# Layer 0: the adjacency range check on the Scalar engine, regrouped from one pass per unit to one pass per half unit

A Trainium2 kernel in raw Bass, reviewed for correctness before it was run.

## The reference

~~~python
import numpy as np
import jax
import jax.numpy as jnp
def _softmax(x, axis=-1):
    return jax.nn.softmax(x, axis=axis)
def _gelu(x):
    return jax.nn.gelu(x, approximate=True)
def _silu(x):
    return jax.nn.silu(x)
def _sigmoid(x):
    return jax.nn.sigmoid(x)
def _layernorm(x, axis=-1, eps=1e-05):
    m = jnp.mean(x, axis=axis, keepdims=True)
    v = jnp.var(x, axis=axis, keepdims=True)
    return (x - m) / jnp.sqrt(v + eps)
def _scatter_add(tgt, idx, src, axis=0):
    return tgt.at[idx].add(src)
def _segment_sum(src, seg, n):
    return jax.ops.segment_sum(src, seg, n)
kernel_name = 'mk_adj_resnorm_d2_adj_r2_1db261'
def setup_inputs(seed: int=0):
    np.random.seed(seed)
    _w = jnp.asarray
    def _rec_inputs():
        import jax
        import jax.numpy as jnp
        _gk = jax.random.key(seed)
        x = -9.806e-05 + 1 * jax.random.normal(jax.random.fold_in(_gk, 1), (4096, 64), jnp.float32)
        _a = jax.random.bernoulli(jax.random.fold_in(_gk, 2), 0.00390625, (4096, 4096))
        _a = jnp.logical_or(_a, jnp.swapaxes(_a, -1, -2))
        _a = jnp.logical_or(_a, jnp.eye(4096, dtype=bool))
        adj = _a.astype(jnp.int32)
        return (x, adj)
    x, adj = _rec_inputs()
    def _L0_gnn_setup():
        import jax, jax.numpy as jnp
        import numpy as np
        N = 4096
        F_IN = 64
        F_OUT = 64
        NEG_SLOPE = 0.01
        MASK_FILL = -1000000000000.0
        key = jax.random.key(seed)
        k1, k2, k3, k4 = jax.random.split(key, 4)
        x = jax.random.normal(k1, (N, F_IN), dtype=jnp.float32)
        adj_matrix = jax.random.randint(k2, (N, N), 0, 2, dtype=jnp.int32)
        W = jax.random.normal(k3, (F_IN, F_OUT), dtype=jnp.float32) * (1.0 / np.sqrt(F_IN))
        a = jax.random.normal(k4, (2 * F_IN, 1), dtype=jnp.float32) * (1.0 / np.sqrt(2 * F_IN))
        return {'x': x, 'adj_matrix': adj_matrix, 'W': W, 'a': a}
    _L0_gnn_all = _L0_gnn_setup()
    _L0_gnn_in = {k: v for k, v in _L0_gnn_all.items() if k in ('W', 'a')}
    del _L0_gnn_all
    def _L1_gnn_setup():
        import jax, jax.numpy as jnp
        import numpy as np
        N = 1024
        ATOM_D = 64
        H = 8
        NB = 8
        D = ATOM_D * H
        NEG_SLOPE = 0.2
        key = jax.random.key(seed)
        ks = jax.random.split(key, 12)
        inp = {'atom_embeddings': jax.random.normal(ks[0], (N, ATOM_D), dtype=jnp.float32), 'edges': jax.random.randint(ks[1], (N, N), -1, NB, dtype=jnp.int32), 'Qw': jax.random.normal(ks[2], (ATOM_D, D), dtype=jnp.float32) / np.sqrt(ATOM_D), 'Qb': jnp.zeros((D,), dtype=jnp.float32), 'Kw': jax.random.normal(ks[3], (ATOM_D, D), dtype=jnp.float32) / np.sqrt(ATOM_D), 'Kb': jnp.zeros((D,), dtype=jnp.float32), 'Vw': jax.random.normal(ks[4], (ATOM_D, D), dtype=jnp.float32) / np.sqrt(ATOM_D), 'Vb': jnp.zeros((D,), dtype=jnp.float32), 'a': jax.random.normal(ks[5], (NB, 2 * D, H), dtype=jnp.float32) * np.sqrt(2.0 / (2 * D + H)) * 1.414, 'Pw': jax.random.normal(ks[6], (D, ATOM_D), dtype=jnp.float32) / np.sqrt(D), 'Pb': jnp.zeros((ATOM_D,), dtype=jnp.float32)}
        return inp
    _L1_gnn_all = _L1_gnn_setup()
    _L1_gnn_in = {k: v for k, v in _L1_gnn_all.items() if k in ('Qw', 'Qb', 'Kw', 'Kb', 'Vw', 'Vb', 'a', 'Pw', 'Pb')}
    del _L1_gnn_all
    return {'x': x, 'adj': adj, 'L0_gnn_W': _L0_gnn_in['W'], 'L0_gnn_a': _L0_gnn_in['a'], 'L1_gnn_Qw': _L1_gnn_in['Qw'], 'L1_gnn_Qb': _L1_gnn_in['Qb'], 'L1_gnn_Kw': _L1_gnn_in['Kw'], 'L1_gnn_Kb': _L1_gnn_in['Kb'], 'L1_gnn_Vw': _L1_gnn_in['Vw'], 'L1_gnn_Vb': _L1_gnn_in['Vb'], 'L1_gnn_a': _L1_gnn_in['a'], 'L1_gnn_Pw': _L1_gnn_in['Pw'], 'L1_gnn_Pb': _L1_gnn_in['Pb']}
def reference(x, adj, L0_gnn_W, L0_gnn_a, L1_gnn_Qw, L1_gnn_Qb, L1_gnn_Kw, L1_gnn_Kb, L1_gnn_Vw, L1_gnn_Vb, L1_gnn_a, L1_gnn_Pw, L1_gnn_Pb):
    import jax
    import jax.numpy as jnp
    def _L0_gnn_ref(x, adj_matrix, W, a):
        import jax, jax.numpy as jnp
        import numpy as np
        N = 4096
        F_IN = 64
        F_OUT = 64
        NEG_SLOPE = 0.01
        MASK_FILL = -1000000000000.0
        h = x @ W
        a1 = a[:F_OUT, 0]
        a2 = a[F_OUT:, 0]
        f1 = h @ a1
        f2 = h @ a2
        e = jax.nn.leaky_relu(f1[:, None] + f2[None, :], NEG_SLOPE)
        e = jnp.where(adj_matrix > 0, e, MASK_FILL)
        attention = jax.nn.softmax(e, axis=1)
        h_prime = attention @ h
        return jax.nn.elu(h_prime)
    def _L1_gnn_ref(atom_embeddings, edges, Qw, Qb, Kw, Kb, Vw, Vb, a, Pw, Pb):
        import jax, jax.numpy as jnp
        import numpy as np
        N = 1024
        ATOM_D = 64
        H = 8
        NB = 8
        D = ATOM_D * H
        NEG_SLOPE = 0.2
        n, d = atom_embeddings.shape
        nb, two_d, h = a.shape
        D_ = two_d // 2
        Q = atom_embeddings @ Qw + Qb
        K = atom_embeddings @ Kw + Kb
        V = atom_embeddings @ Vw + Vb
        A1 = a[:, :D_, :]
        A2 = a[:, D_:, :]
        S1 = jnp.einsum('id,kdh->ikh', Q, A1)
        S2 = jnp.einsum('jd,kdh->jkh', K, A2)
        kidx = jnp.clip(edges, 0, nb - 1)
        rows = jnp.arange(n)
        e = S1[rows[:, None], kidx] + S2[rows[None, :], kidx]
        valid = (edges >= 0)[..., None]
        e = jnp.where(valid, jax.nn.leaky_relu(e, negative_slope=NEG_SLOPE), 0.0)
        attn = jax.nn.softmax(e, axis=1)
        Vh = V.reshape(n, h, d)
        out = jnp.einsum('ijh,jhd->ihd', attn, Vh).reshape(n, h * d)
        return out @ Pw + Pb
    x = _layernorm(x + _L0_gnn_ref(x, adj, L0_gnn_W, L0_gnn_a), axis=-1)
    x = _layernorm(x + _L1_gnn_ref(x, adj, L1_gnn_Qw, L1_gnn_Qb, L1_gnn_Kw, L1_gnn_Kb, L1_gnn_Vw, L1_gnn_Vb, L1_gnn_a, L1_gnn_Pw, L1_gnn_Pb), axis=-1)
    return x
_drawn_inputs = setup_inputs
def setup_inputs(seed=0):
    import zlib
    import numpy as np
    out = dict(_drawn_inputs(seed))
    spreads = {'L1_gnn_Qb': (0.0, 0.8),
     'L1_gnn_Kb': (0.0, 0.8),
     'L1_gnn_Vb': (0.0, 0.1),
     'L1_gnn_Pb': (0.0, 0.1)}
    factors = {}
    for name, (base, spread) in spreads.items():
        noise = np.random.default_rng([zlib.crc32(name.encode()), seed]).standard_normal(out[name].shape)
        drawn = base * np.exp(spread * noise) if base else spread * noise
        out[name] = jnp.asarray(drawn.astype(out[name].dtype))
    for name, factor in factors.items():
        out[name] = (out[name] * factor).astype(out[name].dtype)
    return out
~~~

## The kernel before

This version passed the check below.

Parts that the change does not touch are left out, as marked.

~~~python
from contextlib import ExitStack
import concourse.bass as bass
from concourse import mybir
F32 = mybir.dt.float32
BF16 = mybir.dt.bfloat16
I8 = mybir.dt.int8
I32 = mybir.dt.int32
ALU = mybir.AluOpType
ACT = mybir.ActivationFunctionType
AX = mybir.AxisListType
P = 128
N = 4096
F = 64
NT = N // P
H = 8
TYPES = 8
KINDS = TYPES + 1
KH = KINDS * H
D1 = F * H
DC = D1 // P
SLOPE0 = 0.01
SLOPE1 = 0.2
EPS = 1e-5
LIMIT = 80.0
IB0 = 1024
IT0 = IB0 // P
UNIT = 512
UNITS = N // UNIT
HALF_J = 2
HALVES = 2 * UNITS
NB0 = N // IB0
RAW = 4
CAPPED = (1, 0)
CAP = 2.0 ** 120
BANK = 512
IB1 = 2048
NB1 = N // IB1
HG = 4
GROUPS = H // HG
VISITS = NB1 * GROUPS
PAIRS = HG // 2
UNROLL = 4
STEPS = NT // UNROLL
class Shared:
    pass
def gat_program(nc, x, xT, adj, w0, w0T, a12, qwT, qb, kwT, kb, vwT, vb, a_cat, pw, pb, out):
    ctx = ExitStack()
    g = Shared()
    g.ctx = ctx
    g.x, g.xT, g.adj, g.w0, g.w0T, g.a12, g.out = x, xT, adj, w0, w0T, a12, out
    g.qwT, g.qb, g.kwT, g.kb, g.vwT, g.vb, g.a_cat, g.pw, g.pb = qwT, qb, kwT, kb, vwT, vb, a_cat, pw, pb
    def dram(name, shape, dt):
        return nc.dram_tensor(name, shape, dt).ap()
    g.codes_dram = dram("codes_t", (N, N), I8)
    g.r0_dram = dram("r0_row", (NT, P), F32)
    g.r_dram = dram("r_rows", (KH, N), F32)
    g.c_dram = dram("c_rows", (KH, N), F32)
    g.acc_dram = dram("acc_t", (VISITS * KINDS, P, PAIRS, IB1), F32)
    with ctx:
        def sb(name, shape, dt, stack=ctx):
            return stack.enter_context(nc.sbuf_tensor(name, shape, dt))
        def sem(name):
            return ctx.enter_context(nc.semaphore(name))
        g.sb, g.sem = sb, sem
        g.ident = sb("ident", [P, P], F32)
        g.ident_b = sb("ident_b", [P, P], BF16)
        g.ones = sb("ones", [P, P], F32)
        g.neg_kind = sb("neg_kind", [P, KINDS], F32)
        g.minus_half = sb("minus_half", [P, 1], F32)
        g.g_fold = sb("g_fold", [P, 2 * KH], F32)
        g.vp_fold = sb("vp_fold", [P, H // 2, 2 * F + 2], F32)
        g.out_bias = sb("out_bias", [P, F], F32)
        g.general = sb("general", [1, 1], I32)
        g.x_sb = sb("x_sb", [P, NT, F], F32)
        g.u_all = sb("u0_all", [P, 2, N], F32)
        g.w0_twice = sb("w0_twice", [P, F], F32)
        g.den_rows = sb("den_rows", [P, 1], F32)
        g.hsum = sb("hsum", [P, F], F32)
        g.off_sum = sb("off_sum", [P, NB0 * UNITS], F32)
        with ExitStack() as first:
            g.tau0 = sb("tau0", [P, NT], F32, first)
            g.x0_w = sb("x0_w", [P, NT, F], F32, first)
            g.w0_rep = sb("w0_rep", [P, NT, 32], F32, first)
            g.r0_bc = sb("r0_bc", [P, N], F32, first)
            g.raw = sb("raw", [P, RAW, IT0, UNIT], I32, first)
            g.raw_loaded = [sem(f"raw_loaded{n}") for n in range(RAW)]
            prepare(nc, g)
            layer0(nc, g)
        g.x1 = sb("x1", [P, NT, F], F32)
        g.x1_one = sb("x1_one", [P, NT * F], F32)
        g.tau = sb("tau", [P, NT * KH], F32)
        g.w_exp = sb("w_exp", [P, NT * KH], F32)
        between(nc, g)
        layer1(nc, g)
        final(nc, g)
class Chain:
    def __init__(self, eng, semaphore):
        self.eng, self.semaphore, self.count = eng, semaphore, 0
    def __call__(self, instruction):
        self.count += 1
        instruction.then_inc(self.semaphore, 1)
        self.eng.wait_ge(self.semaphore, self.count)
def over_rows(ap, shape):
    return ap.unsqueeze(1).to_broadcast(shape)
def over_columns(ap, shape):
    return ap.unsqueeze(2).to_broadcast(shape)
def load_adj(sp, g, b, u):
    rows = g.adj[bass.ds(b * IB0, IB0), u * UNIT:(u + 1) * UNIT]
    sp.dma_start(g.raw[:, u % RAW, :, :], rows.rearrange("(t p) j -> p t j", p=P)).then_inc(g.raw_loaded[u % RAW], 16)
def either(eng, g, program):
    flag = eng.value_load(g.general[0:1, 0:1], min_val=0, max_val=1)
    with eng.If(flag != 0):
        program(KINDS)
    with eng.Else():
        program(2)
def prepare(nc, g):
    sem = g.sem
    tau0, x0_w, r0_bc = g.tau0, g.x0_w, g.r0_bc
    loaded, w_loaded = sem("inputs_loaded"), sem("weights_loaded")
    consts = sem("consts_ready")
    dve_step = sem("prep_dve_step")
    pe_wa, wa_copied = sem("pe_wa"), sem("wa_copied")
    pe_f, f_copied = sem("pe_f"), sem("f_copied")
    pe_fold, pe_maxT, max_row = sem("pe_fold"), sem("pe_maxT"), sem("max_row")
    pe_beta, expo_ready, exps_done = sem("pe_beta"), sem("expo_ready"), sem("exps_done")
    pe_rT, r_copied, r_stored, r_bcast = sem("pe_rT"), sem("r_copied"), sem("r_stored"), sem("r_bcast")
    fold_in, pe_xsum, xsum_copied, pe_hsum = sem("fold_in"), sem("pe_xsum"), sem("xsum_copied"), sem("pe_hsum")
    NP = H // 2
    with ExitStack() as local:
        xT_sb = g.sb("xT_sb", [F, N], F32, local)
        w0T_sb = g.sb("w0T_sb", [F, F], F32, local)
        a12_sb = g.sb("a12_sb", [F, 2], F32, local)
        wa = g.sb("wa", [F, 2], F32, local)
        f12 = g.sb("f12", [P, NT, 2], F32, local)
# ... lines 135 to 151 left out
        ps = [local.enter_context(nc.psum_tensor(f"prep_ps{i}", [P, BANK], F32)) for i in range(8)]
# ... lines 153 to 178 left out
        def _(pool):
# ... lines 180 to 185 left out
            pool.memset(g.ones[:], 1.0).then_inc(consts, 1)
            pool.memset(g.minus_half[:], -0.5).then_inc(consts, 1)
            for k in range(KINDS):
                code = k if k < TYPES else -1
                pool.memset(g.neg_kind[:, k:k + 1], float(-code)).then_inc(consts, 1)
        CONSTS = 6 + KINDS
        @block.scalar
# ... lines 193 to 201 left out
        def _(dve):
# ... lines 203 to 232 left out
            for s in range(2):
                cols = slice(s * F, (s + 1) * F - 1)
                nc.vector.tensor_tensor(qk_d[:, :, cols], qk_m[:, :, 0:F - 1],
                                        qk_m[:, :, F - 1:F].to_broadcast([P, 2 * DC, F - 1]),
# ... lines 237 to 248 left out
            for s in range(2):
                rows = slice(s * F, (s + 1) * F)
                step(nc.vector.tensor_copy(g.vp_fold[rows, :, s * F:(s + 1) * F],
                                           ps[3][rows, 0:NP * F].rearrange("p (q c) -> p q c", q=NP)))
                step(nc.vector.tensor_copy(
                    g.vp_fold[rows, :, 2 * F + s:2 * F + s + 1],
                    over_rows(g.ident[rows, (s + 1) * F - 1:(s + 1) * F], [F, NP, 1])))
            step(nc.vector.tensor_copy(g.out_bias[:], ps[4][:, 0:F]))
        @block.tensor
        def _(pe):
            pe.wait_ge(loaded, 16 * len(first_inputs))
            nc.tensor.matmul(ps[0][0:F, 0:2], w0T_sb[:], a12_sb[:], start=True, stop=True).then_inc(pe_wa, 1)
            pe.wait_ge(wa_copied, 1)
            for t in range(NT):
                last = nc.tensor.matmul(ps[1][:, 2 * t:2 * t + 2], xT_sb[:, t * P:(t + 1) * P], wa[:],
                                        start=True, stop=True)
            last.then_inc(pe_f, 1)
            pe.wait_ge(consts, CONSTS)
            pe.wait_ge(f_copied, 1)
            nc.tensor.transpose(ps[5][0:1, 0:P], f2_max[:], g.ident[:]).then_inc(pe_maxT, 1)
            pe.wait_ge(max_row, 1)
            nc.tensor.matmul(ps[5][:, P:P + 1], g.ones[0:1, :], beta1[:], start=True, stop=True).then_inc(pe_beta, 1)
            pe.wait_ge(exps_done, 1)
            nc.tensor.transpose(ps[0][0:NT, 128:256], r0[:], g.ident[:]).then_inc(pe_rT, 1)
            for t in range(NT):
                last = nc.tensor.matmul(ps[6][0:F, 0:P], g.x_sb[:, t, :], g.ones[:], start=(t == 0),
                                        stop=(t == NT - 1))
            last.then_inc(pe_xsum, 1)
            pe.wait_ge(xsum_copied, 1)
            nc.tensor.matmul(ps[7][:, 0:F], xsum[:], g.w0_twice[0:F, :], start=True, stop=True).then_inc(pe_hsum, 1)
            pe.wait_ge(w_loaded, 16 * len(weights))
            pe.wait_ge(fold_in, H + 5)
            for s in range(2):
                for d in range(DC):
                    nc.tensor.matmul(ps[2][:, s * TYPES * H:(s + 1) * TYPES * H], qk_d[:, s * DC + d, :],
                                     a_sb[:, s * DC + d, :], start=(d == 0), stop=(d == DC - 1))
            for h in range(H):
                rows = slice((h % 2) * F, (h % 2 + 1) * F)
                nc.tensor.matmul(ps[3][rows, (h // 2) * F:(h // 2 + 1) * F], vwT_d[:, h, :], pw_sb[:, h, :],
                                 start=True, stop=True)
            nc.tensor.matmul(ps[4][:, 0:F], g.ones[0:1, :], pb_sb[:], start=True, stop=False)
            for h in range(H):
                last = nc.tensor.matmul(ps[4][:, 0:F], vb_bc[:, h, :], pw_sb[:, h, :], start=False,
                                        stop=(h == H - 1))
            last.then_inc(pe_fold, 1)
def layer0(nc, g):
    sem = g.sem
    code_ready = sem("code_ready")
    squared = sem("squared")
    transposed = sem("transposed")
    dense_ready = sem("dense_ready")
    t_ready = sem("t0_ready")
    multiplied = sem("multiplied")
    codes_out = sem("codes_out")
    codes_stored = [sem(f"codes_stored{n}") for n in range(2)]
    cap_ready = sem("cap_ready")
    u_copied = sem("u_copied")
    CREDIT = 4
    T_CREDIT = 2 * HALF_J
    DENSE = 2 * HALF_J - sum(CAPPED)
    with ExitStack() as local:
        code = g.sb("code", [P, 2, IT0, UNIT], BF16, local)
        junk = g.sb("junk", [P, IT0 * UNIT], BF16, local)
        dense = g.sb("dense", [P, HALF_J, IB0], F32, local)
        t0 = g.sb("t0", [P, 2, HALF_J, IB0], F32, local)
        code_t = g.sb("code_t", [P, 2, HALF_J, IB0], I8, local)
        cap = g.sb("cap", [P, IB0], BF16, local)
        tp = local.enter_context(nc.psum_tensor("tp", [P, 2, HALF_J, IB0], BF16))
        u_ps = local.enter_context(nc.psum_tensor("u_ps", [P, 2, IB0], F32))
        block = local.enter_context(nc.Block())
        @block.sync
        def _(sp):
            def load_block(b, first):
                for u in range(first, UNITS):
                    sp.wait_ge(code_ready, b * UNITS + (u + 1 - RAW))
                    load_adj(sp, g, b, u)
            load_block(0, RAW)
            with sp.Fori(1, NB0) as b:
                load_block(b, 0)
        @block.vector
        def _(dve):
            dve.sem_inc(t_ready, T_CREDIT)
            def clip(b, u):
                unit = b * UNITS + u
                dve.wait_ge(g.raw_loaded[u % RAW], b * (16 * UNITS // RAW) + 16 * (u // RAW + 1))
                dve.wait_ge(squared, unit + 1)
                dve.wait_ge(transposed, 2 * unit + 2)
                nc.vector.tensor_scalar(code[:, u % 2, :, :].rearrange("p t j -> p (t j)"),
                                        g.raw[:, u % RAW, :, :].rearrange("p t j -> p (t j)"),
                                        float(TYPES - 1), -1.0, ALU.min, ALU.max).then_inc(code_ready, 1)
            def block_of_targets(b, last_block):
                for u in range(UNITS):
                    unit = b * UNITS + u
                    for n in range(2):
                        half = (b * UNITS + u) * 2 + n
                        row = g.r0_bc[:, bass.ds(b * IB0, IB0)]
                        by_code = HALF_J - CAPPED[n]
                        for a in range(by_code):
                            jt = (u * 2 + n) * HALF_J + a
                            dve.wait_ge(t_ready, half * HALF_J + (T_CREDIT - HALF_J + a + 1))
                            nc.vector.tensor_scalar(dense[:, a, :], row, g.tau0[:, jt:jt + 1], None,
                                                    ALU.max).then_inc(dense_ready, 1)
                        dve.wait_ge(codes_out, half + 1)
                        dve.wait_ge(multiplied, half + 1)
                        for a in range(by_code):
                            dve.wait_ge(dense_ready, unit * DENSE + n * (HALF_J - CAPPED[0]) + a + 1)
                            nc.vector.scalar_tensor_tensor(t0[:, n, a, :], code_t[:, n, a, :], 0.0, dense[:, a, :],
                                                           ALU.is_gt, ALU.mult).then_inc(t_ready, 1)
                        if CAPPED[n]:
                            jt = (u * 2 + n) * HALF_J + by_code
                            dve.wait_ge(cap_ready, unit + 1)
                            nc.vector.scalar_tensor_tensor(t0[:, n, by_code, :], row, g.tau0[:, jt:jt + 1], cap[:],
                                                           ALU.max, ALU.min).then_inc(t_ready, 1)
                        if n == 0 and u + 1 < UNITS:
                            clip(b, u + 1)
                        elif n == 0 and not last_block:
                            clip(b + 1, 0)
            clip(0, 0)
            with dve.Fori(0, NB0 - 1) as b:
                block_of_targets(b, False)
            block_of_targets(NB0 - 1, True)
        @block.scalar
        def _(act):
            act.sem_inc(squared, 2)
            for n in range(2):
                act.sem_inc(codes_stored[n], 16)
            with act.Fori(0, NB0) as b:
                for u in range(UNITS):
                    unit = b * UNITS + u
                    for n in range(2):
                        half = unit * 2 + n
                        act.wait_ge(transposed, half + 1 + CREDIT)
                        act.wait_ge(codes_stored[n], 16 * unit + 16)
                        act.wait_ge(t_ready, half * HALF_J + HALF_J)
                        nc.scalar.activation(code_t[:, n, :, :].rearrange("p a i -> p (a i)"),
                                             tp[:, n, :, :].rearrange("p a i -> p (a i)"),
                                             ACT.Copy).then_inc(codes_out, 1)
                        if CAPPED[n]:
                            nc.scalar.activation(cap[:], tp[:, n, HALF_J - 1, :], ACT.Relu,
                                                 scale=CAP).then_inc(cap_ready, 1)
                        if n == 1:
                            nc.scalar.activation(junk[:], code[:, u % 2, :, :].rearrange("p t j -> p (t j)"),
                                                 ACT.Square, bias=g.minus_half[:],
                                                 accum_out=g.off_sum[:, bass.ds(unit, 1)]).then_inc(squared, 1)
                        act.wait_ge(codes_out, half + 1)
                        rows = (u * 2 + n) * HALF_J * P
                        dst = g.codes_dram[rows:rows + HALF_J * P, bass.ds(b * IB0, IB0)]
                        act.dma_start(dst.rearrange("(a p) i -> p a i", p=P),
                                      code_t[:, n, :, :]).then_inc(codes_stored[n], 16)
                act.wait_ge(multiplied, b * HALVES + HALVES + 2)
                for s in range(2):
                    nc.scalar.activation(g.u_all[:, s, bass.ds(b * IB0, IB0)], u_ps[:, s, :],
                                         ACT.Copy).then_inc(u_copied, 1)
            for n in range(2):
                act.wait_ge(codes_stored[n], 16 * (NB0 * UNITS + 1))
        @block.tensor
        def _(pe):
            pe.sem_inc(transposed, CREDIT)
            pe.sem_inc(multiplied, 2)
            def transpose(b, u, n):
                half = (b * UNITS + u) * 2 + n
                if n == 0:
                    pe.wait_ge(code_ready, b * UNITS + u + 1)
                if not isinstance(half, int) or half >= 2:
                    pe.wait_ge(codes_out, half - 1)
                    if CAPPED[n]:
                        pe.wait_ge(cap_ready, b * UNITS + u)
                for a in range(HALF_J):
                    for t in range(IT0):
                        j = (n * HALF_J + a) * P
                        last = nc.tensor.transpose(tp[:, n, a, t * P:(t + 1) * P], code[:, u % 2, t, j:j + P],
                                                   g.ident_b[:])
                last.then_inc(transposed, 1)
            def add_numerators(b, u, n):
                half = (b * UNITS + u) * 2 + n
                if u == 0 and n == 0 and (not isinstance(b, int) or b >= 1):
                    pe.wait_ge(u_copied, 2 * b)
                pe.wait_ge(t_ready, half * HALF_J + (T_CREDIT + HALF_J))
                jt = (u * 2 + n) * HALF_J
                for c in range(0, IB0, BANK):
                    for a in range(HALF_J):
                        nc.tensor.matmul(u_ps[a * F:(a + 1) * F, 0, c:c + BANK], g.x0_w[:, jt + a, :],
                                         t0[:, n, a, c:c + BANK], start=(jt == 0), stop=(jt == NT - HALF_J))
            def add_denominators(b, u, n):
                jt = (u * 2 + n) * HALF_J
                for c in range(0, IB0, BANK):
                    for a in range(HALF_J):
                        r = (jt + a) % 4 * 32
                        last = nc.tensor.matmul(u_ps[r:r + 32, 1, c:c + BANK], g.w0_rep[:, jt + a, :],
                                                t0[:, n, a, c:c + BANK], start=(jt < 4), stop=(jt >= NT - 4))
                last.then_inc(multiplied, 1)
            order = [(u, n) for u in range(UNITS) for n in range(2)]
            def block_of_targets(b, last_block):
                for m, (u, n) in enumerate(order):
                    add_numerators(b, u, n)
                    if m + 2 < HALVES:
                        transpose(b, *order[m + 2])
                    elif not last_block:
                        transpose(b + 1, 0, n)
# ... lines 448 to 450 left out
            block_of_targets(0, False)
            with pe.Fori(1, NB0 - 1) as b:
                block_of_targets(b, False)
            block_of_targets(NB0 - 1, True)
def between(nc, g):
    sem = g.sem
# ... lines 457 to 467 left out
    TG = BANK // P
    BANKS = 7
    with ExitStack() as local:
        z = g.sb("z", [P, NT], F32, local)
        den = g.sb("den", [P, NT], F32, local)
        rec = g.sb("rec", [P, NT], F32, local)
        ha = g.sb("ha", [P, NT, F], F32, local)
        hb = g.sb("hb", [P, NT, F], F32, local)
        x1T = g.sb("x1T", [P, N // 2], F32, local)
        s12_all = g.sb("s12", [P, NT * 2 * KH], F32, local)
        b_max = g.sb("b_max", [P, KH], F32, local)
        beta_col = g.sb("beta_col", [KH, 1], F32, local)
        beta_d = g.sb("beta_d", [KH, KH], F32, local)
        beta_r = g.sb("beta_r", [P, KH], F32, local)
        e_r_all = g.sb("e_r", [P, NT * KH], F32, local)
        e_t_all = g.sb("e_t", [P, NT * KH], F32, local)
        e_c_all = g.sb("e_c", [P, NT * KH], F32, local)
        m_max = g.sb("m_max", [P, NT, H], F32, local)
        rowsT = g.sb("rowsT", [P, 2, N], F32, local)
        off_max = g.sb("off_max", [P, 1], F32, local)
        off_row = g.sb("off_row", [1, 1], F32, local)
        ps_all = local.enter_context(nc.psum_tensor("mid_ps", [P, 8, BANK], F32))
        ps = [ps_all[:, i, :] for i in range(8)]
        num_banks = NT * F // BANK
        num0 = ps_all[:, 0:num_banks, :].rearrange("p n (t c) -> p (n t) c", c=F)
        den0 = ps_all[:, num_banks, 0:NT]
        block = local.enter_context(nc.Block())
        x1_one = g.x1_one[:].rearrange("p (t c) -> p t c", c=F)
        def tables(kinds):
            wide = kinds * H
            def table(ap):
                return ap[:, 0:NT * wide].rearrange("p (t c) -> p t c", c=wide)
            s12 = s12_all[:, 0:NT * 2 * wide].rearrange("p (t s c) -> p t s c", s=2, c=wide)
            return wide, s12, table(e_r_all), table(e_t_all), table(e_c_all)
        def score_groups(wide):
            tiles = min(BANK // (2 * wide), 8)
            return [(odd, t, min(tiles, NT // 2 - t)) for t in range(0, NT // 2, tiles) for odd in range(2)]
        def row_groups(wide):
            tiles = 8 if 8 * wide <= P else 1
            return tiles, NT // (tiles * TG)
        @block.gpsimd
        def _(pool):
            pool.memset(x1_one[:, :, F - 1:F], 1.0).then_inc(ones_set, 1)
        @block.vector
        def _(dve):
            step = Chain(dve, dve_step)
            nc.vector.tensor_reduce(off_max[:], g.off_sum[:], AX.X, ALU.max).then_inc(flag_max, 1)
            dve.wait_ge(den_made, 1)
            step(nc.vector.tensor_scalar(z[:], den0, 0.0, None, ALU.is_equal))
            step(nc.vector.scalar_tensor_tensor(den[:], z[:], float(N), den0, ALU.mult, ALU.add))
            step(nc.vector.reciprocal(rec[:], den[:]))
            step(nc.vector.tensor_tensor(ha[:], over_rows(g.hsum[:], [P, NT, F]), over_columns(z[:], [P, NT, F]),
                                         ALU.mult))
            dve.wait_ge(num_made, 1)
            step(nc.vector.tensor_tensor(ha[:], ha[:], num0, ALU.add))
            nc.vector.tensor_tensor(ha[:], ha[:], over_columns(rec[:], [P, NT, F]), ALU.mult).then_inc(elu_in, 1)
            dve.wait_ge(elu_in, 1)
            step(nc.vector.tensor_reduce(off_row[:], ps[7][0:1, BANK - P:BANK], AX.X, ALU.max))
            quiet = float(IT0 * UNIT) / 4.0
            nc.vector.tensor_scalar(g.general[:], off_row[:], quiet, None, ALU.is_gt).then_inc(flag_row, 1)
            dve.wait_ge(elu_exp, 1)
            step(nc.vector.scalar_tensor_tensor(ha[:], ha[:], 0.0, g.x_sb[:], ALU.max, ALU.add))
            dve.wait_ge(elu_exp, 2)
            step(nc.vector.scalar_tensor_tensor(ha[:], hb[:], -1.0, ha[:], ALU.add, ALU.add))
            step(nc.vector.tensor_reduce(z[:], ha[:], AX.X, ALU.add))
            step(nc.vector.tensor_scalar(z[:], z[:], 1.0 / F, None, ALU.mult))
            nc.vector.tensor_tensor(ha[:], ha[:], over_columns(z[:], [P, NT, F]), ALU.subtract).then_inc(centered, 1)
            dve.wait_ge(squares, 1)
            step(nc.vector.tensor_reduce(den[:], hb[:], AX.X, ALU.add))
            nc.vector.tensor_scalar(den[:], den[:], 1.0 / F, EPS, ALU.mult, ALU.add).then_inc(var_ready, 1)
            dve.wait_ge(root, 1)
            step(nc.vector.reciprocal(rec[:], rec[:]))
            nc.vector.tensor_tensor(g.x1[:], ha[:], over_columns(rec[:], [P, NT, F]), ALU.mult).then_inc(x1_ready, 1)
            for n in range(NT // 2 // TG):
                dve.wait_ge(xT_made, n + 1)
                nc.vector.tensor_copy(x1T[:, n * BANK:(n + 1) * BANK], ps[n]).then_inc(xT_copied, 1)
            dve.wait_ge(flag_row, 1)
            def program(kinds):
                step = Chain(dve, tables_step)
                wide, s12, e_r, e_t, e_c = tables(kinds)
                by_parity = s12_all[:, 0:NT * 2 * wide].rearrange("p (t o c) -> p t o c", o=2, c=2 * wide)
                for n, (odd, first, m) in enumerate(score_groups(wide)):
                    dve.wait_ge(s_made, n + 1)
                    nc.vector.tensor_copy(by_parity[:, first:first + m, odd, :],
                                          ps[n % BANKS][:, 0:m * 2 * wide].rearrange("p (t c) -> p t c", t=m)
                                          ).then_inc(s_copied, 1)
                dve.wait_ge(s_copied, len(score_groups(wide)))
                nc.vector.tensor_reduce(b_max[:, 0:wide], s12[:, :, 1, :].rearrange("p t c -> p c t"), AX.X,
                                        ALU.max).then_inc(max_ready, 1)
                dve.wait_ge(max_made, 1)
                step(nc.vector.tensor_reduce(beta_col[0:wide, :], ps[7][0:wide, 0:P], AX.X, ALU.max))
                nc.vector.tensor_scalar(beta_d[0:wide, 0:wide], g.ident[0:wide, 0:wide], beta_col[0:wide, :], None,
                                        ALU.mult).then_inc(beta_diag, 1)
                dve.wait_ge(beta_made, 1)
                step(nc.vector.tensor_copy(beta_r[:, 0:wide], ps[7][:, P:P + wide]))
                shape = [P, NT, wide]
                step(nc.vector.tensor_tensor(e_r, s12[:, :, 0, :], over_rows(beta_r[:, 0:wide], shape), ALU.add))
                step(nc.vector.scalar_tensor_tensor(e_c, e_r, SLOPE1, e_r, ALU.mult, ALU.max))
                step(nc.vector.tensor_scalar(e_r, e_r, 1.0 - SLOPE1, LIMIT, ALU.mult, ALU.min))
                step(nc.vector.tensor_tensor(e_t, s12[:, :, 1, :], over_rows(beta_r[:, 0:wide], shape),
                                             ALU.subtract))
                nc.vector.tensor_scalar(e_t, e_t, -LIMIT, None, ALU.max).then_inc(expo_ready, 1)
                step(nc.vector.tensor_reduce(m_max[:], e_c.rearrange("p t (k h) -> p t h k", h=H), AX.X, ALU.max))
                for k in range(kinds):
                    cols = slice(k * H, (k + 1) * H)
                    step(nc.vector.tensor_tensor(e_c[:, :, cols], e_c[:, :, cols], m_max[:], ALU.subtract))
                step(nc.vector.tensor_scalar(s12[:, :, 0, :], e_r, 0.0, None, ALU.max))
                nc.vector.tensor_tensor(e_c, e_c, s12[:, :, 0, :], ALU.subtract).then_inc(expo_ready, 1)
                tiles, groups = row_groups(wide)
                for n in range(2 * groups):
                    s, m = divmod(n, groups)
                    dve.wait_ge(rows_made, n + 1)
                    nc.vector.tensor_copy(rowsT[0:tiles * wide, s, m * BANK:(m + 1) * BANK],
                                          ps[n % BANKS][0:tiles * wide, :]).then_inc(rows_copied, 1)
            either(dve, g, program)
        @block.scalar
        def _(act):
# ... lines 585 to 588 left out
            act.wait_ge(centered, 1)
            nc.scalar.activation(hb[:], ha[:], ACT.Square).then_inc(squares, 1)
            act.wait_ge(var_ready, 1)
            nc.scalar.activation(rec[:], den[:], ACT.Sqrt).then_inc(root, 1)
# ... lines 593 to 606 left out
        def _(pe):
# ... lines 608 to 626 left out
            def program(kinds):
# ... lines 628 to 630 left out
                for n, (odd, first, m) in enumerate(score_groups(wide)):
                    if n >= BANKS:
                        pe.wait_ge(s_copied, n - BANKS + 1)
                    half = slice(odd * F, (odd + 1) * F)
                    for t in range(m):
                        last = nc.tensor.matmul(ps[n % BANKS][:, t * 2 * wide:(t + 1) * 2 * wide],
                                                x1T[half, (first + t) * P:(first + t + 1) * P], folded[half, :, :],
                                                start=True, stop=True)
                    last.then_inc(s_made, 1)
# ... lines 640 to 671 left out
def layer1(nc, g):
# ... lines 673 to 684 left out
    T_CREDIT = UNROLL * HG
    P_CREDIT = UNROLL * PAIRS
    FACTORS_AT = 4
    with ExitStack() as local:
        rows = g.sb("rows", [P, HG, IB1], F32, local)
        factors = g.sb("factors", [P, PAIRS, IB1], F32, local)
        u_sb = g.sb("u1_sb", [P, PAIRS, IB1], F32, local)
# ... lines 692 to 697 left out
        u_ps = local.enter_context(nc.psum_tensor("u1_ps", [P, PAIRS, IB1], F32))
# ... lines 699 to 714 left out
        def _(sp):
            sp.sem_inc(sums_stored, 16)
            def program(kinds):
                def load_codes(v, s, number):
                    b = v // GROUPS
                    for n in range(UNROLL):
                        sp.wait_ge(mask_ready, number * UNROLL + n + 1)
                        src = g.codes_dram[bass.ds((s * UNROLL + n) * P, P), bass.ds(b * IB1, IB1)]
                        sp.dma_start(codes[:, n, :], src).then_inc(codes_loaded[n], 16)
                def store_sums(p):
                    sp.wait_ge(weighed, p * PAIRS + PAIRS)
                    dst = g.acc_dram[bass.ds(p, 1), :, :, :].rearrange("v p q i -> (v p) (q i)")
                    sp.dma_start(dst, u_sb[:].rearrange("p q i -> p (q i)")).then_inc(sums_stored, 16)
                def one_pass(v, k, p, first=False):
                    b, group = v // GROUPS, v % GROUPS
                    for h in range(HG):
                        sp.wait_ge(t_ready, p * (NT * HG) + (T_CREDIT - HG + h + 1))
                        src = g.r_dram[bass.ds(k * H + group * HG + h, 1), bass.ds(b * IB1, IB1)]
                        sp.dma_start(rows[:, h, :], src.to_broadcast([P, IB1])).then_inc(rows_loaded[h], 16)
                    with sp.Fori(1, FACTORS_AT) as s:
                        load_codes(v, s, p * STEPS + s)
                    if not first:
                        store_sums(p - 1)
                    for q in range(PAIRS):
                        for s in range(2):
                            src = g.c_dram[bass.ds(k * H + group * HG + (2 * q + s), 1), bass.ds(b * IB1, IB1)]
                            sp.dma_start(factors[s * F:(s + 1) * F, q, :],
                                         src.to_broadcast([F, IB1])).then_inc(factors_loaded, 16)
# ... lines 743 to 753 left out
        def _(act):
            act.sem_inc(mask_ready, UNROLL)
            def program(kinds):
                wide = kinds * H
                def set_kind(k, number):
                    nc.scalar.activation(kind[:], g.neg_kind[:, bass.ds(k, 1)], ACT.Copy).then_inc(kind_set, 1)
                    act.wait_ge(kind_set, number + 1)
                def make_masks(v, k, s, number):
                    for n in range(UNROLL):
# ... lines 763 to 766 left out
                        act.wait_ge(codes_loaded[n], 16 * number + 16)
                        nc.scalar.activation(off_kind[:, n % 2, :], codes[:, n, :], ACT.Square,
                                             bias=kind[:]).then_inc(mask_square, 1)
                        for h in range(HG):
                            col = (s * UNROLL + n) * wide + k * H + (v % GROUPS) * HG + h
                            last = nc.scalar.activation(x_w[:, n, h, :], g.x1_one[:, bass.ds((s * UNROLL + n) * F, F)],
                                                        ACT.Copy, scale=g.w_exp[:, bass.ds(col, 1)])
                        last.then_inc(w_ready, 1)
                        act.wait_ge(mask_square, tile + 1)
                        nc.scalar.activation(mask[:, n, :], off_kind[:, n % 2, :], ACT.Relu, bias=1.0,
                                             scale=-1.0).then_inc(mask_ready, 1)
                def one_pass(v, k, p):
# ... lines 779 to 789 left out
        def _(dve):
            dve.sem_inc(t_ready, T_CREDIT)
            def program(kinds):
                wide = kinds * H
                def one_pass(v, k, p):
                    def step(s, first):
                        for n in range(UNROLL):
                            tile = p * NT + s * UNROLL + n
                            dve.wait_ge(mask_ready, tile + 1 + UNROLL)
                            for h in range(HG):
# ... lines 800 to 805 left out
                                nc.vector.scalar_tensor_tensor(
                                    t1[:, q, h % 2, :], rows[:, h, :], g.tau[:, bass.ds(col, 1)], mask[:, n, :],
                                    ALU.max, ALU.mult).then_inc(t_ready, 1)
                    step(0, True)
# ... lines 810 to 820 left out
        def _(pe):
            pe.sem_inc(pairs_done, P_CREDIT)
            def program(kinds):
                def multiply(tile, p, n, first, last_tile):
# ... lines 825 to 845 left out
def final(nc, g):
# ... lines 847 to 853 left out
    ITC = 2
    CHUNKS = NT // ITC
    SLOTS = 2
    HP = H // 2
    WIDE = 256
    with ExitStack() as local:
# ... lines 860 to 867 left out
        ps = local.enter_context(nc.psum_tensor("fin_ps", [P, SLOTS, ITC * HP, WIDE], F32))
# ... lines 869 to 938 left out
        def _(act):
            act.wait_ge(centered, 1)
            nc.scalar.activation(sq[:], o[:], ACT.Square).then_inc(squares, 1)
            act.wait_ge(var_ready, 1)
            nc.scalar.activation(rec[:], var[:], ACT.Sqrt).then_inc(root, 1)
def kernel(**inputs):
# ... lines 945 to 961 left out
    args = {name: nc.dram_tensor(f"in_{name}", a.shape, mybir.dt.from_np(a.dtype), kind="ExternalInput").ap()
            for name, a in arrays.items()}
    out = nc.dram_tensor("out_nodes", (N, F), F32, kind="ExternalOutput").ap()
# ... lines 965 to 968 left out
~~~

## The change

The Scalar engine checks whether any clipped adjacency code lies outside {0, 1} by summing (code − 0.5)² over each unit. The change splits that sum in two, so each half of a unit squares four of the eight row tiles and the Scalar engine's load is more even across the halves. `off_sum` gets one column per half, `junk` shrinks to half its size, the `squared` counts double, and the `quiet` threshold is halved to match.

~~~diff
--- before.py
+++ after.py
@@ -75,9 +75,9 @@
         g.u_all = sb("u0_all", [P, 2, N], F32)
         g.w0_twice = sb("w0_twice", [P, F], F32)
         g.den_rows = sb("den_rows", [P, 1], F32)
         g.hsum = sb("hsum", [P, F], F32)
-        g.off_sum = sb("off_sum", [P, NB0 * UNITS], F32)
+        g.off_sum = sb("off_sum", [P, NB0 * HALVES], F32)
         with ExitStack() as first:
             g.tau0 = sb("tau0", [P, NT], F32, first)
             g.x0_w = sb("x0_w", [P, NT, F], F32, first)
             g.w0_rep = sb("w0_rep", [P, NT, 32], F32, first)
@@ -307,9 +307,9 @@
     T_CREDIT = 2 * HALF_J
     DENSE = 2 * HALF_J - sum(CAPPED)
     with ExitStack() as local:
         code = g.sb("code", [P, 2, IT0, UNIT], BF16, local)
-        junk = g.sb("junk", [P, IT0 * UNIT], BF16, local)
+        junk = g.sb("junk", [P, IT0 // 2 * UNIT], BF16, local)
         dense = g.sb("dense", [P, HALF_J, IB0], F32, local)
         t0 = g.sb("t0", [P, 2, HALF_J, IB0], F32, local)
         code_t = g.sb("code_t", [P, 2, HALF_J, IB0], I8, local)
         cap = g.sb("cap", [P, IB0], BF16, local)
@@ -330,9 +330,9 @@
             dve.sem_inc(t_ready, T_CREDIT)
             def clip(b, u):
                 unit = b * UNITS + u
                 dve.wait_ge(g.raw_loaded[u % RAW], b * (16 * UNITS // RAW) + 16 * (u // RAW + 1))
-                dve.wait_ge(squared, unit + 1)
+                dve.wait_ge(squared, 2 * unit + 2)
                 dve.wait_ge(transposed, 2 * unit + 2)
                 nc.vector.tensor_scalar(code[:, u % 2, :, :].rearrange("p t j -> p (t j)"),
                                         g.raw[:, u % RAW, :, :].rearrange("p t j -> p (t j)"),
                                         float(TYPES - 1), -1.0, ALU.min, ALU.max).then_inc(code_ready, 1)
@@ -368,9 +368,9 @@
                 block_of_targets(b, False)
             block_of_targets(NB0 - 1, True)
         @block.scalar
         def _(act):
-            act.sem_inc(squared, 2)
+            act.sem_inc(squared, 4)
             for n in range(2):
                 act.sem_inc(codes_stored[n], 16)
             with act.Fori(0, NB0) as b:
                 for u in range(UNITS):
@@ -385,12 +385,12 @@
                                              ACT.Copy).then_inc(codes_out, 1)
                         if CAPPED[n]:
                             nc.scalar.activation(cap[:], tp[:, n, HALF_J - 1, :], ACT.Relu,
                                                  scale=CAP).then_inc(cap_ready, 1)
-                        if n == 1:
-                            nc.scalar.activation(junk[:], code[:, u % 2, :, :].rearrange("p t j -> p (t j)"),
-                                                 ACT.Square, bias=g.minus_half[:],
-                                                 accum_out=g.off_sum[:, bass.ds(unit, 1)]).then_inc(squared, 1)
+                        rows = slice(n * IT0 // 2, (n + 1) * IT0 // 2)
+                        nc.scalar.activation(junk[:], code[:, u % 2, rows, :].rearrange("p t j -> p (t j)"),
+                                             ACT.Square, bias=g.minus_half[:],
+                                             accum_out=g.off_sum[:, bass.ds(half, 1)]).then_inc(squared, 1)
                         act.wait_ge(codes_out, half + 1)
                         rows = (u * 2 + n) * HALF_J * P
                         dst = g.codes_dram[rows:rows + HALF_J * P, bass.ds(b * IB0, IB0)]
                         act.dma_start(dst.rearrange("(a p) i -> p a i", p=P),
@@ -522,9 +522,9 @@
             step(nc.vector.tensor_tensor(ha[:], ha[:], num0, ALU.add))
             nc.vector.tensor_tensor(ha[:], ha[:], over_columns(rec[:], [P, NT, F]), ALU.mult).then_inc(elu_in, 1)
             dve.wait_ge(elu_in, 1)
             step(nc.vector.tensor_reduce(off_row[:], ps[7][0:1, BANK - P:BANK], AX.X, ALU.max))
-            quiet = float(IT0 * UNIT) / 4.0
+            quiet = float(IT0 // 2 * UNIT) / 4.0
             nc.vector.tensor_scalar(g.general[:], off_row[:], quiet, None, ALU.is_gt).then_inc(flag_row, 1)
             dve.wait_ge(elu_exp, 1)
             step(nc.vector.scalar_tensor_tensor(ha[:], ha[:], 0.0, g.x_sb[:], ALU.max, ALU.add))
             dve.wait_ge(elu_exp, 2)
~~~

## The check

The check is the build for the chip, then a run in the instruction-level simulator with its race detector on. The run must end, and the outputs must be finite and agree with the reference within bounds. The ways it can end:

A. it passes
B. a data race: two accesses to the same memory (SBUF, PSUM or DRAM) that nothing orders, a PSUM bank conflict among them
C. a semaphore race: a wait that different increments can meet, or an increment or clear that is not ordered with a wait and can change what the wait sees
D. deadlock or hang: instructions wait on each other for ever, whether the build finds the cycle, the simulator stops, or the run times out
E. NaN or inf turns up in an output or on the way
F. wrong values: finite, but they differ from the reference by more than the check allows
G. a read of memory that was never written or still holds another tile's data, or an access out of bounds
H. the build refuses the kernel: no space, an operand or instruction that the hardware rules do not allow, or a check of the builder such as low-precision accumulation
I. the chip stops the program with an error

## The review, before the run

**Semaphore `squared`.** Credit is now 4, with two increments per unit. `clip` waits for `2 * unit + 2`, so it needs 2·unit − 2 real increments, which is both halves of every unit up to unit − 2. That is the last user of `code[:, unit % 2]`. The old wait, `unit + 1` with credit 2, meant the same. The total is 4 + 64 = 68. Only the Scalar engine increments it and only the Vector engine waits on it.

**Reading `code` at n = 0.** The Square follows `act.wait_ge(transposed, half + 1 + CREDIT)`. The PE's n = 0 transpose waited for `code_ready` of this unit, and a single `clip` writes all eight row tiles. Rows 0..3 are therefore ready, and rows 4..7 at n = 1 as well.

**Deadlock.** At (u, 0) the Vector engine calls `clip(b, u + 1)`, which needs the squares of unit u − 1. The Scalar engine reaches those after transposes and `t_ready` counts of earlier halves. The dependency depth is unchanged, and the n = 0 square only comes earlier.

**Indices and shapes.** `rows` is 0:4, then 4:8. The flattened input is 4·512 = 2048, equal to the new `junk`. The later `rows = (u * 2 + n) * HALF_J * P` rebinds the name before the DMA uses it. `half` runs 0..63 and `off_sum` has 4·16 = 64 columns, so `tensor_reduce` reads no unwritten column.

**Numerics.** Codes 0 and 1 each give 0.25, so a clean half sums to exactly 512. `quiet` is 2048/4 = 512, and `is_gt` stays false. Any other code adds at least 2.25 in place of 0.25, so the flag rises.

**Space.** `junk` gives back 4 KiB in layer 0. `off_sum` costs 128 bytes that persist into layer 1. Some layer 1 allocations are not shown, but so small an increase is unlikely to overflow.

**`junk`, the doubtful place.** It is one buffer, and every Square overwrites it in full.

- Before the change, Squares ran only at n = 1. Between Square(u) and Square(u + 1) the Scalar engine issued the n = 0 copy into `code_t` and then ran `act.wait_ge(codes_out, half + 1)` on that copy. The copy is younger than Square(u) on an in-order engine, so its completion also proved that the first `junk` write had finished.
- Now the order is copy(u,0), Square(u,0), wait for copy(u,0), DMA, the waits of the next half, copy(u,1), cap, Square(u,1). The `codes_out` wait covers a copy older than Square(u,0). The wait on copy(u,1) comes only after Square(u,1).
- The waits ahead of copy(u,1) do not help. `codes_stored[1]` covers the store of unit u − 1. `t_ready` covers half − 2. The transpose of half (u,1) waits only for `codes_out` of half − 2, and for the cap of unit u − 1 where it applies.
- `squared` is awaited only by the Vector engine, whose dependent clip is for a later unit.

Two adjacent Squares therefore write the same 4096 bytes per partition with no semaphore between them. The same holds from (u,1) to (u + 1,0).

Whether the detector objects depends on how it treats one engine's own instructions. The rest of the kernel suggests that it does. `dense` has a wait on `t_ready` that only guards the Vector engine against its own earlier read. `off_kind` has two slots and a `mask_square` wait, which protects the Scalar engine from itself. Nothing in the visible Scalar or Vector code overwrites a buffer without such a wait. The values in `junk` are never used, so the outputs would be correct regardless.

The least trusted line is `nc.scalar.activation(junk[:], code[:, u % 2, rows, :]...`. A second `junk` slot indexed by n, or a Scalar wait on the previous `squared`, would close the gap.

A 0.30, B 0.62, C 0.01, D 0.01, E 0.01, F 0.02, G 0.01, H 0.02, I 0.00

Forecast: B

## The result

The version failed with a data race.

~~~text
RaceCondition: Single-core race (core 0)
WRITE(junk) without proper synchronization with prior op WRITE(junk) which is Activation instruction #15, but this WRITE is only synchronized with Activation instructions through #13.
Prior Instruction I-1007 : ACT Activation out=[dt.bfloat16@junk_set:[[2048, 128], [1, 2048]], dt.float32@off_sum_set:R[Activation_tmp_1005][[64, 128], [1, 1]]] in=[dt.bfloat16@code_set:[[8192, 128], [1, 2048]], dt.float32@minus_half_set:[[1, 128], [1, 1]], 1, 0] func=ActivationFunctionType.Square  update:S[squared]++1
Current Instruction I-1028 : ACT Activation out=[dt.bfloat16@junk_set:[[2048, 128], [1, 2048]], dt.float32@off_sum_set:R[Activation_tmp_1026][[64, 128], [1, 1]]] in=[dt.bfloat16@code_set+2048:[[8192, 128], [1, 2048]], dt.float32@minus_half_set:[[1, 128], [1, 1]], 1, 0] func=ActivationFunctionType.Square  update:S[squared]++1
~~~

## The repair

A later version passed the same check. Against the failing version:

~~~diff
--- before.py
+++ after.py
@@ -302,19 +302,19 @@
     codes_out = sem("codes_out")
     codes_stored = [sem(f"codes_stored{n}") for n in range(2)]
     cap_ready = sem("cap_ready")
     u_copied = sem("u_copied")
     CREDIT = 4
     T_CREDIT = 2 * HALF_J
     DENSE = 2 * HALF_J - sum(CAPPED)
     with ExitStack() as local:
         code = g.sb("code", [P, 2, IT0, UNIT], BF16, local)
-        junk = g.sb("junk", [P, IT0 // 2 * UNIT], BF16, local)
+        junk = g.sb("junk", [P, 2, IT0 // 2 * UNIT], BF16, local)
         dense = g.sb("dense", [P, HALF_J, IB0], F32, local)
         t0 = g.sb("t0", [P, 2, HALF_J, IB0], F32, local)
         code_t = g.sb("code_t", [P, 2, HALF_J, IB0], I8, local)
         cap = g.sb("cap", [P, IB0], BF16, local)
         tp = local.enter_context(nc.psum_tensor("tp", [P, 2, HALF_J, IB0], BF16))
         u_ps = local.enter_context(nc.psum_tensor("u_ps", [P, 2, IB0], F32))
         block = local.enter_context(nc.Block())
         @block.sync
         def _(sp):
@@ -381,19 +381,19 @@
                         act.wait_ge(codes_stored[n], 16 * unit + 16)
                         act.wait_ge(t_ready, half * HALF_J + HALF_J)
                         nc.scalar.activation(code_t[:, n, :, :].rearrange("p a i -> p (a i)"),
                                              tp[:, n, :, :].rearrange("p a i -> p (a i)"),
                                              ACT.Copy).then_inc(codes_out, 1)
                         if CAPPED[n]:
                             nc.scalar.activation(cap[:], tp[:, n, HALF_J - 1, :], ACT.Relu,
                                                  scale=CAP).then_inc(cap_ready, 1)
                         rows = slice(n * IT0 // 2, (n + 1) * IT0 // 2)
-                        nc.scalar.activation(junk[:], code[:, u % 2, rows, :].rearrange("p t j -> p (t j)"),
+                        nc.scalar.activation(junk[:, n, :], code[:, u % 2, rows, :].rearrange("p t j -> p (t j)"),
                                              ACT.Square, bias=g.minus_half[:],
                                              accum_out=g.off_sum[:, bass.ds(half, 1)]).then_inc(squared, 1)
                         act.wait_ge(codes_out, half + 1)
                         rows = (u * 2 + n) * HALF_J * P
                         dst = g.codes_dram[rows:rows + HALF_J * P, bass.ds(b * IB0, IB0)]
                         act.dma_start(dst.rearrange("(a p) i -> p a i", p=P),
                                       code_t[:, n, :, :]).then_inc(codes_stored[n], 16)
                 act.wait_ge(multiplied, b * HALVES + HALVES + 2)
                 for s in range(2):
~~~

## Which parts matter

Each of these was run through the same check:

- only the part of the repair at lines 311 to 311 (from `junk = g.sb("junk", [P, IT0 // 2 * UNIT], BF16, local)`) of the failing version: was refused by the build ("AssertionError: activation free size mismatch: AP[0] has 4096 elements per partition, AP[1] has 2048 elements per partition /   line 965, in kernel: gat_program(nc, out=out, **args) /   line 88, in gat_program: layer0(nc, g)")
- only the part of the repair at lines 390 to 390 (from `nc.scalar.activation(junk[:], code[:, u % 2, rows, :].rearrange("p t j`) of the failing version: was refused by the build ("IndexError: too many indices for AP: access pattern is 2-dimensional, but 3 were indexed /   line 965, in kernel: gat_program(nc, out=out, **args) /   line 88, in gat_program: layer0(nc, g)")

## Why

**The fault.** `junk` is one buffer of `IT0 // 2 * UNIT` = 2048 bf16 elements per partition, and after the change every half overwrites it in full. Two consecutive writes have nothing between them that waits for the first to finish.

`CAPPED = (1, 0)`, so within one unit the Scalar engine's code order is:

1. n = 0: copy into `code_t`, the Relu into `cap`, and Square(n = 0) into `junk`.
2. `act.wait_ge(codes_out, half + 1)`, then the DMA start.
3. n = 1: the waits on `transposed`, `codes_stored[1]` and `t_ready`, the copy, and Square(n = 1) into `junk`.
4. `act.wait_ge(codes_out, half + 1)` again.

The wait in step 2 is met by the copy of n = 0, which stands two Activation instructions before Square(n = 0). It proves the copy complete and says nothing about the Square. The waits in step 3 lead back only to older work:

- `codes_stored[1]` asks for the store of the previous unit.
- `t_ready` asks for the products two halves back.
- `transposed` leads to PE waits on earlier copies, caps and products and on a clip, and the only squares that clip asks for are those of unit − 2 and before.

**The message.** The prior write is "Activation instruction #15", and the current one is "only synchronized with Activation instructions through #13". That is the gap of copy, cap, Square. The operands agree: the prior instruction reads `code_set` and the current one `code_set+2048`. Row tiles 4 to 7 of a slot begin at 4 · 512 = 2048, so these are the n = 0 and n = 1 Squares of one even-numbered unit.

Both write `[[2048, 128], [1, 2048]]` of `junk_set`. Only the dead output collides, because each `accum_out` has its own `off_sum` column.

The pair (u, 1), (u + 1, 0) is equally unordered by reading, though the tool stopped before naming it.

**Why the version before passed.** Squares ran only at n = 1. The next unit's n = 0 copy is younger than that Square. The `codes_out` wait on that copy therefore came after the old Square had finished and before the new one was issued.

**The repair.** `junk` becomes `[P, 2, IT0 // 2 * UNIT]` and the Square writes `junk[:, n, :]`. The n = 0 and n = 1 Squares no longer share bytes.

The same slot is written again one unit later, and an existing wait now orders that:

- After Square(u, 0) comes copy(u, 1), and the `codes_out` wait on it precedes Square(u + 1, 0).
- After Square(u, 1) comes copy(u + 1, 0), and the wait on it precedes Square(u + 1, 1).

The repair therefore gives a real order between writes to the same bytes and does not merely silence the check. It costs 8 KiB per partition, the size `junk` had before the change.

The repair's two lines belong together, and there is no third. The declaration alone was refused with a 4096 against 2048 element mismatch, and the index alone with "too many indices for AP". These two runs show only that neither line builds without the other. They do not test the race.

The doubled `squared` counts, the credit of 4, the 64 columns of `off_sum` and the halved `quiet` are unchanged in the passing version, so none of them was at fault.

A Scalar wait such as `act.wait_ge(squared, half + 4)` before each Square should also order the writes, at the price of a stall (not run).

**Not settled.** The lines of `prepare` that are left out hold Scalar instructions, so the absolute number 15 cannot be counted to a particular unit.

## On a chip

No harm to the result is to be expected, because no printed line reads `junk` and each sum goes to its own `off_sum` column; this rests on the code. The Trainium skill's VectorE page measures stale same-engine reads without a semaphore, but that is a read after a write, and nothing shown measures two overlapping writes by the Scalar engine.

## The review in hindsight

The review forecast B and named the buffer, the pair of Squares and the repair that later passed. The deciding step was asking which instruction the `codes_out` wait proves complete, before and after the change: "The wait on copy(u,1) comes only after Square(u,1)." It then showed that the other waits ahead of the second Square reach only older work. It also used the kernel's habit of guarding an engine against itself as evidence that the detector would object.

One detail is wrong. The review lists "copy(u,1), cap, Square(u,1)", but `CAPPED = (1, 0)` and `if CAPPED[n]:` put the cap in the n = 0 half. The order is copy(u,0), cap, Square(u,0), which is why the tool's numbers are 13 and 15 rather than adjacent. The slip does not affect the conclusion.

## What to carry to other kernels

When an instruction is made to run more often, look again at every output it overwrites, including scratch that nobody reads: here the race detector counted two writes by the same engine, the Scalar engine, with no wait between them. Ask which instruction each wait proves complete, since a wait on an instruction older than the write does not cover that write, while here a wait on a younger instruction of the in-order Scalar engine did; check for each engine or DMA queue whether it finishes its work in order. A buffer that was safe because an unrelated wait fell between two uses can lose that cover when the uses move closer together; two slots can bring the old wait back into play.
